# A change to a kernel

A Trainium2 kernel in raw Bass. Each change is traced through the code before it is run; then its result is given, and at the end why.

## The inputs

The reference program's inputs, by name, type and shape:

~~~text
x: float32 [16, 128, 128]
ctx_1024: float32 [16, 128, 128]
mask_BxSxS_ik0: int32 [16, 128, 128]
mask_BxSxS2_if1: int32 [16, 128, 128]
L0_xattn_sa_wq: float32 [128, 128]
L0_xattn_sa_bq: float32 [128]
L0_xattn_sa_wk: float32 [128, 128]
L0_xattn_sa_bk: float32 [128]
L0_xattn_sa_wv: float32 [128, 128]
L0_xattn_sa_bv: float32 [128]
L0_xattn_sa_wo: float32 [128, 128]
L0_xattn_sa_bo: float32 [128]
L0_xattn_ca_wq: float32 [128, 128]
L0_xattn_ca_bq: float32 [128]
L0_xattn_ca_wk: float32 [128, 128]
L0_xattn_ca_bk: float32 [128]
L0_xattn_ca_wv: float32 [128, 128]
L0_xattn_ca_bv: float32 [128]
L0_xattn_ca_wo: float32 [128, 128]
L0_xattn_ca_bo: float32 [128]
L0_xattn_r_w: float32 [128, 8]
L0_xattn_r_b: float32 [8]
L0_xattn_e_w1: float32 [8, 128, 512]
L0_xattn_e_b1: float32 [8, 512]
L0_xattn_e_w2: float32 [8, 512, 128]
L0_xattn_e_b2: float32 [8, 128]
L0_xattn_n1_g: float32 [128]
L0_xattn_n1_b: float32 [128]
L0_xattn_n2_g: float32 [128]
L0_xattn_n2_b: float32 [128]
L0_xattn_n3_g: float32 [128]
L0_xattn_n3_b: float32 [128]
L1_xattn_norm1_w: float32 [128]
L1_xattn_norm2_w: float32 [128]
L1_xattn_norm3_w: float32 [128]
L1_xattn_sa_wq: float32 [128, 128]
L1_xattn_sa_wk: float32 [128, 128]
L1_xattn_sa_wv: float32 [128, 128]
L1_xattn_sa_wo: float32 [128, 128]
L1_xattn_ca_wq: float32 [128, 128]
L1_xattn_ca_wk: float32 [128, 128]
L1_xattn_ca_wv: float32 [128, 128]
L1_xattn_ca_wo: float32 [128, 128]
L1_xattn_gate_w: float32 [8, 128]
L1_xattn_exp_w1: float32 [8, 512, 128]
L1_xattn_exp_w2: float32 [8, 128, 512]
L1_xattn_sh_w1: float32 [512, 128]
L1_xattn_sh_w2: float32 [128, 512]
~~~

## The kernel

This version passes the check below. Parts that the changes do not touch are left out, as marked.

~~~python
from contextlib import ExitStack
import concourse.bass as bass
from concourse import mybir
F32 = mybir.dt.float32
BF16 = mybir.dt.bfloat16
I32 = mybir.dt.int32
ALU = mybir.AluOpType
ACT = mybir.ActivationFunctionType
AX = mybir.AxisListType
B, S, D = 16, 128, 128
H, HD = 16, 8
E0, E1, HID = 8, 9, 512
NE = 8
GB = 4
GROUPS = B // GB
T = GB * S
# ... lines 17 to 19 left out
KR = HALF * HD + SR
LSTEPS = 2 * GB
# ... lines 22 to 27 stand in the diff
BIG = 1e30
ROWS = ["sa_bv", "ca_bv", "sa_bo", "ca_bo", "n1_g", "n1_b", "n2_g", "n2_b", "n3_g", "n3_b"]
# ... lines 30 to 32 left out
        self.sem, self.per = sem, per
    def at(self, turn, k):
        return turn * self.per + k
def moe_first(m):
    return sum((E0, E1)[j // 2] for j in range(m))
def moe_pieces(l):
    n = (E0, E1)[l]
    out = [("h", 0, c) for c in range(HC)]
    for e in range(1, n):
        h, y = [("h", e, c) for c in range(HC)], [("y", e - 1, b) for b in range(GB)]
        if l == 0 and e == 2:
            out += [h[0], ("gt",), h[1], ("b2",), h[2], y[0], h[3], *y[1:]]
# ... lines 45 to 64 stand in the diff
               before, out):
    ctx = ExitStack()
    with ctx:
# ... lines 68 to 71 left out
        WA = sb("WA", [128, 16, 128])
# ... lines 73 to 77 left out
        CR = sb("CR", [128, 1])
# ... lines 79 to 82 left out
        ID = sb("ID", [128, 128])
# ... lines 84 to 89 left out
        Xin = sb("Xin", [128, GB, D])
        XFin = sb("XFin", [128, T])
        CF = [sb(f"CF{i}", [128, T]) for i in range(2)]
        X = [sb(f"X{i}", [128, GB, D]) for i in range(2)]
        XA = sb("XA", [128, T])
# ... lines 95 to 101 left out
        KX = [sb(f"KX{i}", [KR, H, S]) for i in range(3)]
# ... lines 103 to 111 left out
        OT = sb("OT", [128, 2, 4, S])
# ... lines 113 to 119 left out
        MV = sb("MV", [128, 2, 2])
        SQ = sb("SQ", [128, D])
        SS = sb("SS", [128, 2])
# ... lines 123 to 127 left out
        JM = sb("JM", [128, GB, 2])
        JS = sb("JS", [128, GB])
        JE = sb("JE", [128, GB])
        JD = sb("JD", [128, 2, GB])
        JT = sb("JT", [128, GB, D])
        HT = sb("HT", [128, 2, HC, T])
        LG = sb("LG", [128, GB, NE])
# ... lines 135 to 143 left out
        G = sb("G", [128, GB, NE])
        GTT = JT[0:NE]
# ... lines 146 to 155 stand in the diff
            return bank[(7, 3)[e % 2]] if m == 3 else bank[7]
        w_in = sig("w_in", 0)
        moe_w = [sig("moe_w0", 0), sig("moe_w1", 0)]
        x_in = sig("x_in", 32)
# ... lines 160 to 162 left out
        out_done = [sig("out_done0", 16), sig("out_done1", 16)]
# ... lines 164 to 168 left out
        N, N0 = STEPS, STEPS // 2
        EX = moe_first(4)
        pk = sig("pk", N)
        pq = sig("pq", N)
        s1 = sig("s1", 4 * N)
        nmt = sig("nmt", N)
        s2 = sig("s2", 4 * N)
        av = sig("av", 4 * N)
        wz = sig("wz", N0)
# ... lines 178 to 186 left out
        jxt = sig("jxt", 2)
        k9 = sig("k9", N)
        va = sig("va", N)
        kb = sig("kb", N)
        mx = sig("mx", 4 * N)
        nm = sig("nm", N)
        ca = sig("ca", N0)
        cw = sig("cw", N0)
# ... lines 195 to 199 left out
        mv = sig("mv", N0)
        ss = sig("ss", N0)
        yn = sig("yn", N)
        lg = sig("lg", 4)
# ... lines 204 to 215 left out
        jm = sig("jm", 2)
        jt = sig("jt", 8)
        js = sig("js", 2)
        jy = sig("jy", 2)
        q9 = sig("q9", N)
        qs = sig("qs", N)
        nmc = sig("nmc", N)
        ce = sig("ce", N0)
        ex = sig("ex", 4 * N)
        otc = sig("otc", N)
        atc = sig("atc", N)
        xtc = sig("xtc", N)
        le = sig("le", 4)
# ... lines 229 to 231 left out
        jxc = sig("jxc", 2)
        x0 = sig("x0", 2)
        ma = sig("ma", 4)
        mz = sig("mz", 4)
        kx = sig("kx", N)
        re = sig("re", N)
        rd = sig("rd", N)
        yg = sig("yg", N0)
        xg = sig("xg", N0)
# ... lines 241 to 248 left out
        def stage(n):
            ph, s = divmod(n, LSTEPS)
# ... lines 251 to 253 left out
        def q_input(n):
            l, g, a, b = stage(n)
            return tok([[XFin, XB], [XA, XB]][l][a], b)
        def kv_input(n):
            l, g, a, b = stage(n)
# ... lines 259 to 268 stand in the diff
        @block.sync
        def _(sp):
            for g in range(2):
                sp.sem_inc(out_done[g].sem, 16)
            consts = [(WA, att_w), (ID, ident), (HM, hmask), (C64, cols64), (RV, None), (CV, cols),
                      (IDB, identb), (GW, gate_w), (B1, b1c), (B2, b2), (BEF, None)]
            def x_load(g):
                sp.dma_start(Xin[:], x_tok[:, bass.ds(g * GB, GB), :]).then_inc(x_in.sem, 16)
            def xf_load(g):
                sp.dma_start(XFin[:], x_feat[:, bass.ds(g * T, T)]).then_inc(xf_in.sem, 16)
            def c_load(g, half):
                sp.dma_start(CF[half][:], ctx_feat[:, bass.ds(g * T, T)])\
                    .then_inc(c_in[half].sem, 16)
            def m_load(g, a):
                for i, m in enumerate(((m_self, m_selfT), (m_cross, m_crossT))[a]):
                    sp.dma_start(MI[:, i], m[:, bass.ds(g * GB, GB), :]).then_inc(m_in.sem, 16)
            xf_load(0)
            for tile, src in consts:
                if src is None:
# ... lines 288 to 290 left out
                    sp.dma_start(dst, src).then_inc(w_in.sem, 16)
                else:
                    sp.dma_start(tile[:], src).then_inc(w_in.sem, 16)
            for t in KX:
                sp.dma_start(t[KR - SR:KR], shift_ones).then_inc(kx_ones.sem, 16)
            c_load(0, 0)
            x_load(0)
            m_load(0, 0)
            for l, (a, b) in enumerate(((w1_0, w2_0), (w1_1, w2_1))):
                for e in range((E0, E1)[l]):
                    sp.dma_start(W1[l][:, e], a[:, e]).then_inc(moe_w[l].sem, 16)
                    sp.dma_start(W2[l][:, e], b[:, e]).then_inc(moe_w[l].sem, 16)
                if l == 0:
                    c_load(1, 1)
            def turn(it, more):
                group = 2 * it
                sp.wait_ge(x0.sem, x0.at(it, 1))
                x_load(group + 1)
                sp.wait_ge(pk.sem, pk.at(it, GB))
                sp.wait_ge(pq.sem, pq.at(it, GB))
                xf_load(group + 1)
                sp.wait_ge(mz.sem, mz.at(it, 1))
# ... lines 313 to 323 stand in the diff
                    sp.wait_ge(mz.sem, mz.at(it, 4))
                    m_load(group + 2, 0)
                    sp.wait_ge(pk.sem, pk.at(it, 3 * LSTEPS))
                    c_load(group + 2, 0)
                    sp.wait_ge(pk.sem, pk.at(it, 4 * LSTEPS))
                    c_load(group + 3, 1)
                for g in range(2):
                    sp.wait_ge(acc.sem, acc.at(it, moe_first(3 + g)))
                    sp.dma_start(out[:, bass.ds((group + g) * GB, GB), :], X[g][:])\
                        .then_inc(out_done[g].sem, 16)
            with sp.Fori(0, TURNS - 1) as it:
                turn(it, True)
            turn(TURNS - 1, False)
            for g in range(2):
                sp.wait_ge(out_done[g].sem, out_done[g].at(TURNS, 16))
        N_CONST = 11
        @block.tensor
        def _(pe):
# ... lines 342 to 345 left out
            with pe.Fori(0, TURNS) as it:
# ... lines 347 to 349 left out
                def proj_kv(n):
# ... lines 351 to 354 left out
                        pe.wait_ge(c_in[g].sem, c_in[g].at(it, 16))
                    if l == 1 and a == 0 and b == 0:
# ... lines 357 to 364 stand in the diff
                                  kv_input(n), start=True, stop=True)
                    pe.matmul(PV, kv_input(n), WA[:, w + 2, :], start=True, stop=True)\
                        .then_inc(pk.sem, 1)
# ... lines 368 to 374 stand in the diff
                    w = w_of(n)
                    for h in range(2):
                        mm = pe.matmul(PQ[:, h * S:(h + 1) * S], WA[:, w, h * 64:h * 64 + 64],
                                       q_input(n), start=True, stop=True)
                    mm.then_inc(pq.sem, 1)
                def scores1(n, g):
                    l, gr_, a, b = stage(n)
                    if g == 0:
                        pe.wait_ge(kb.sem, kb.at(it, n + 1))
                        pe.wait_ge(qs.sem, qs.at(it, n + 1))
# ... lines 385 to 391 stand in the diff
                    if l:
                        pe.matmul(o[:], IDB[:],
                                  MA[gr_][:, 2 * a, b:b + 1, :].broadcast_to((128, 4, S)),
                                  start=True, stop=False, skip_group_check=True)
                    pe.matmul(o[:], QS[n % 4][:, g // 2, :], KB[n % 2][:, 4 * g:4 * g + 4, :],
# ... lines 397 to 412 stand in the diff
                    mm.then_inc(nmt.sem, 1)
                def scores2(n, g):
                    l, gr_, a, b = stage(n)
                    q = 4 * n + g
# ... lines 417 to 423 stand in the diff
                    if l:
                        pe.matmul(o[:], IDB[:],
                                  MA[gr_][:, 2 * a + 1, b:b + 1, :].broadcast_to((128, 4, S)),
                                  start=True, stop=False, skip_group_check=True)
                    for j in range(4):
                        mm = pe.matmul(o[:, j * S:(j + 1) * S], KX[n % 3][:, 4 * g + j, :],
                                       Q9[n % 4][:, g // 2, :], start=not l, stop=True,
                                       skip_group_check=True)
                    mm.then_inc(s2.sem, 1)
                def values(n, g):
                    pe.wait_ge(ex.sem, ex.at(it, 4 * n + g + 1))
                    if g == 0:
                        pe.wait_ge(va.sem, va.at(it, n + 1))
                        if n:
                            pe.wait_ge(otc.sem, otc.at(it, n))
                    for j in range(4):
                        mm = pe.matmul(OB[32 * j:32 * j + HD + 1, g * S:(g + 1) * S],
                                       VA[n % 4][:, 4 * g + j, :], PT[:, g, j, :],
                                       start=True, stop=True, skip_group_check=True)
                    mm.then_inc(av.sem, 1)
                def masked_values(n):
# ... lines 445 to 453 stand in the diff
                              VA[n % 4][:].rearrange("p h d -> p (h d)"), start=True, stop=True)\
                        .then_inc(wz.sem, 1)
                def token_major(n):
                    pe.wait_ge(otc.sem, otc.at(it, n + 1))
                    if n:
                        pe.wait_ge(rr.sem, rr.at(it, n))
                    for g in range(4):
                        mm = pe.transpose(TB[:, g * 128:(g + 1) * 128], OT[:, n % 2, g, :], ID[:])
# ... lines 462 to 468 stand in the diff
                    pe.transpose(MB[:, 0:128], AN[:, n % 2, :], ID[:]).then_inc(ant.sem, 1)
                def out_proj(n):
                    pe.wait_ge(atc.sem, atc.at(it, n + 1))
                    pe.matmul(TB[:, 0:128], AT[:, n % 2, :], WA[:, w_of(n) + 3, :],
# ... lines 473 to 488 stand in the diff
                    if m < 2:
                        pe.wait_ge(moe_w[0].sem, 16 * 2 * E0)
                    else:
# ... lines 492 to 501 stand in the diff
                    mm.then_inc(lgt.sem, 1)
                    if m == 3:
                        pe.wait_ge(mx.sem, mx.at(it, 4 * N))
                        pe.wait_ge(ex.sem, ex.at(it, 4 * N))
                        pe.wait_ge(otc.sem, otc.at(it, N))
                        pe.wait_ge(rr.sem, rr.at(it, N))
                def hidden(m, e, c):
                    l, g = divmod(m, 2)
# ... lines 510 to 516 left out
                def expert_out(m, e, b):
                    l, g = divmod(m, 2)
                    if b == 0:
                        sig_, at = hidden_done(m, HC * (e + 1))
                        pe.wait_ge(sig_.sem, sig_.at(it, at))
                        if e == 0:
                            pe.wait_ge(lg.sem, lg.at(it, m + 1))
# ... lines 524 to 529 left out
                    for c in range(HC):
                        mm = pe.matmul(y_bank(m, e)[:, b * 128:(b + 1) * 128],
# ... lines 532 to 534 left out
                    if b == GB - 1:
                        mm.then_inc(yt.sem, 1)
                def gates_back(m):
                    pe.wait_ge(gg.sem, gg.at(it, m + 1))
                    pe.wait_ge(acc.sem, acc.at(it, moe_first(m) + 1))
                    for b in range(GB):
                        mm = pe.transpose(bank[7][0:NE, b * 128:(b + 1) * 128], G[:, b, :], ID[:])
                    mm.then_inc(gtt.sem, 1)
                def gates_b2(m):
                    pe.wait_ge(gtc.sem, gtc.at(it, m + 1))
                    for b in range(GB):
                        mm = pe.matmul(bank[7][:, b * 128:(b + 1) * 128], GTT[:, b, :], B2[:],
                                       start=True, stop=True)
                    mm.then_inc(b2t.sem, 1)
                def experts(ps):
                    for m, kind, *at in ps:
                        if kind == "lg":
                            logits(m)
                        elif kind == "h":
                            hidden(m, *at)
                        elif kind == "y":
                            expert_out(m, *at)
                        elif kind == "gt":
# ... lines 558 to 620 stand in the diff
        def _(act):
            act.wait_ge(w_in.sem, 16 * N_CONST)
            act.wait_ge(c_zero.sem, 1)
            for a in range(2):
                for h in range(2):
                    act.activation(QB[:, 2 * a + h:2 * a + h + 1], C64[:, 4 * a + h:4 * a + h + 1],
                                   ACT.Copy, scale=SCALE).then_inc(c_qb.sem, 1)
            act.activation(CR[:], col("norm1_w"), ACT.Copy, scale=float(D) ** 0.5)\
                .then_inc(c_qb.sem, 1)
            act.wait_ge(c_qb.sem, 5)
            with act.Fori(0, TURNS) as it:
                def queries(n):
                    l, g, a, b = stage(n)
                    act.wait_ge(pq.sem, pq.at(it, n + 1))
                    if l == 0:
                        for h in range(2):
                            i = act.activation(Q9[n % 4][0:64, h, :], PQ[:, h * S:(h + 1) * S],
                                               ACT.Identity, scale=SCALE,
                                               bias=QB[:, 2 * a + h:2 * a + h + 1])
                    else:
                        i = act.activation(Q9[n % 4][0:64, :, :].rearrange("p h t -> p (h t)"), PQ,
                                           ACT.Copy, scale=SCALE)
                    i.then_inc(q9.sem, 1)
                    act.wait_ge(q9.sem, q9.at(it, n + 1))
                    act.activation(QS[n % 4][0:64, :, :], Q9[n % 4][0:64, :, :], ACT.Copy)\
                        .then_inc(qs.sem, 1)
                def exps(n, g):
                    act.wait_ge(s2.sem, s2.at(it, 4 * n + g + 1))
                    act.activation(PT[:, g], s2_bank(n, g)[:], ACT.Exp).then_inc(ex.sem, 1)
                def shift_copy(n):
                    act.wait_ge(nmt.sem, nmt.at(it, n + 1))
                    act.activation(Q9[n % 4][64:96, :, :],
                                   MB[0:SR, 0:2 * S].rearrange("p (h t) -> p h t", h=2),
                                   ACT.Copy).then_inc(nmc.sem, 1)
                    if n >= N0:
                        act.wait_ge(ca.sem, ca.at(it, n - N0 + 1))
                        act.activation(CE[:, n % 2], CA[:, n % 2], ACT.Exp).then_inc(ce.sem, 1)
                def values_copy(n):
                    act.wait_ge(av.sem, av.at(it, 4 * n + 4))
                    act.activation(OT[:, n % 2].rearrange("p g t -> p (g t)"), OB[:],
                                   ACT.Copy).then_inc(otc.sem, 1)
                def heads_copy(n):
                    act.wait_ge(ant.sem, ant.at(it, n + 1))
                    act.activation(AT[:, n % 2, :], MB[:, 0:128], ACT.Copy).then_inc(atc.sem, 1)
                def norm_scale(n):
                    l, g, a, b = stage(n)
                    name = [["n1", "n2"], ["norm2", "norm3"]][l][a]
                    act.wait_ge(xtt.sem, xtt.at(it, n + 1))
                    act.activation(tok((XB, XC[g])[a], b), MB[:, 0:128], ACT.Identity,
                                   scale=col(name + ("_w" if l else "_g")),
                                   bias=0.0 if l else col(name + "_b")).then_inc(xtc.sem, 1)
                def experts(ps):
                    for m, kind, *at in ps:
                        if kind == "le":
                            act.wait_ge(lz.sem, lz.at(it, m + 1))
                            act.activation(LE[:], LZ[:], ACT.Exp).then_inc(le.sem, 1)
                        elif kind == "gt":
                            act.wait_ge(gtt.sem, gtt.at(it, m + 1))
                            act.activation(GTT[:].rearrange("p b t -> p (b t)"), bank[7][0:NE, :],
                                           ACT.Copy).then_inc(gtc.sem, 1)
                        elif kind == "h":
# ... lines 682 to 685 left out
                                               bias=B1[:, e, c:c + 1]).then_inc(hr.sem, 1)
# ... lines 687 to 729 stand in the diff
            dve.memset(NM[:], 0.0)
# ... lines 731 to 742 left out
            dve.tensor_tensor(BS[:, 0], row("n1_b"), row("ca_bo"), ALU.add).then_inc(c_bs.sem, 1)
            dve.tensor_copy(BS[:, 1], row("n2_b")).then_inc(c_bs.sem, 1)
            with dve.Fori(0, TURNS) as it:
                def keys_values(n):
# ... lines 747 to 765 left out
                def keys_bf16(n):
                    dve.wait_ge(kx.sem, kx.at(it, n + 1))
                    dve.tensor_copy(KB[n % 2][0:64], KX[n % 3][0:64]).then_inc(kb.sem, 1)
                def row_max(n, g):
                    dve.wait_ge(s1.sem, s1.at(it, 4 * n + g + 1))
                    dve.tensor_reduce(MX[:, n % 2, 4 * g:4 * g + 4],
                                      s1_bank(n, g)[:].rearrange("p (j k) -> p j k", j=4),
                                      AX.X, ALU.max).then_inc(mx.sem, 1)
                def shift(n):
# ... lines 775 to 786 left out
                def masked_sum(n):
                    m = n - N0
                    dve.wait_ge(wz.sem, wz.at(it, m + 1))
                    dve.wait_ge(ce.sem, ce.at(it, m + 1))
                    c = CE[:, n % 2].rearrange("p (h o) -> p h o", o=1)\
                        .broadcast_to((128, H, HD + 1))
                    dve.tensor_tensor(CW[:, n % 2],
                                      PB[:, 0:H * (HD + 1)].rearrange("p (h d) -> p h d", h=H),
                                      c, ALU.mult).then_inc(cw.sem, 1)
                def normalise(n):
# ... lines 797 to 811 left out
                def residual(n):
                    l, g, a, b = stage(n)
                    dve.wait_ge(zo.sem, zo.at(it, n + 1))
                    if l == 0:
# ... lines 816 to 819 left out
                        slot = n % 2
# ... lines 821 to 834 left out
                def norm_out(n):
# ... lines 836 to 846 left out
                def mask_floor(g):
# ... lines 848 to 862 left out
                def junction_stats(m):
                    dve.wait_ge(acc.sem, acc.at(it, moe_first(m + 1)))
                    for b in range(GB):
                        i = dve.bn_stats(JB[:, b], X[m][:, b])
                    i.then_inc(jb.sem, 1)
                    dve.wait_ge(jb.sem, jb.at(it, m + 1))
                    dve.tensor_copy(TICK[:, 2:3], JB[:, 0, 0:1])
                    for b in range(GB):
                        i = dve.bn_aggr(JM[:, b], JB[:, b])
                    i.then_inc(jm.sem, 1)
                def junction_norm(m):
# ... lines 874 to 887 left out
                def junction_rms(m):
                    dve.wait_ge(jd.sem, jd.at(it, 2 * m + 2))
                    dve.wait_ge(js.sem, js.at(it, m + 1))
                    dve.tensor_tensor(JT[:], X[m][:], per_batch(JD[:, 1]), ALU.mult)\
                        .then_inc(jy.sem, 1)
                def rank(m):
# ... lines 894 to 903 left out
                    for b in range(GB):
                        other = LG[:, b:b + 1, :].broadcast_to((128, NE, NE))
                        own = LG[:, b, :].rearrange("p (i o) -> p i o", o=1)\
# ... lines 907 to 935 left out
                def add_expert(m, e):
# ... lines 937 to 945 left out
                    if e == NE:
                        dve.scalar_tensor_tensor(X[g][:].rearrange("p b d -> p (b d)"), y[:], 0.5,
                                                 X[g][:].rearrange("p b d -> p (b d)"), ALU.mult,
                                                 ALU.add).then_inc(acc.sem, 1)
                        return
                    for b in range(GB):
                        i = dve.scalar_tensor_tensor(
                            X[g][:, b], y[:, b * 128:(b + 1) * 128], G[:, b, e:e + 1],
                            X[g][:, b], ALU.mult, ALU.add)
                    i.then_inc(acc.sem, 1)
                def experts(ps):
                    for m, kind, *at in ps:
                        if kind == "lg":
                            rank(m)
                        elif kind == "le":
                            gates(m)
                        elif kind == "h" and m >= 2:
# ... lines 963 to 965 left out
                            dve.scalar_tensor_tensor(HT[:, e % 2, c, :], HT[:, e % 2, c, :], 1.0,
                                                     h_bank(m, c)[:], ALU.add, ALU.mult)\
# ... lines 968 to 970 left out
                        elif kind == "b2":
                            dve.wait_ge(b2t.sem, b2t.at(it, m + 1))
                            dve.wait_ge(acc.sem, acc.at(it, moe_first(m) + 1))
# ... lines 974 to 1029 stand in the diff
            pool.memset(EXPN[:, 0:1], -0.5)
            pool.memset(EXPN[:, 1:2], EPS)
# ... lines 1032 to 1034 left out
            with pool.Fori(0, TURNS) as it:
                def spread(n):
# ... lines 1037 to 1048 left out
                def inverse_root(src, eps, n):
                    slot = n % 2
                    pool.tensor_tensor(RE[:, slot:slot + 1], src, EXPN[:, eps:eps + 1], ALU.add)\
                        .then_inc(re.sem, 1)
                    pool.wait_ge(re.sem, re.at(it, n + 1))
                    pool.tensor_tensor(RD[:, slot:slot + 1], RE[:, slot:slot + 1], EXPN[:, 0:1],
                                       ALU.pow).then_inc(rd.sem, 1)
                def junction_root(src, eps, m, k):
                    pool.tensor_tensor(JE[:], src, EXPN[:, eps:eps + 1].broadcast_to((128, GB)),
                                       ALU.add).then_inc(je.sem, 1)
                    pool.wait_ge(je.sem, je.at(it, 2 * m + k + 1))
                    pool.tensor_tensor(JD[:, k], JE[:], EXPN[:, 0:1].broadcast_to((128, GB)),
                                       ALU.pow).then_inc(jd.sem, 1)
                def affine(n):
                    l, g, a, b = stage(n)
                    pool.wait_ge(yn.sem, yn.at(it, n + 1))
                    pool.tensor_tensor(YG[:], YN[:, n % 2], row(("n1_g", "n2_g")[a]), ALU.mult)\
                        .then_inc(yg.sem, 1)
                    pool.wait_ge(yg.sem, yg.at(it, n + 1))
                    pool.tensor_tensor(X[g][:, b], YG[:], BS[:, a], ALU.add).then_inc(xg.sem, 1)
                def group_masks(g, a):
                    pool.wait_ge(m_in.sem, m_in.at(it, 32 * (2 * g + a + 1)))
                    pool.tensor_tensor(TICK[:, 0:1], EXPN[:, 0:1], EXPN[:, 0:1], ALU.mult)
                    pool.tensor_scalar(MA[g][:, 2 * a:2 * a + 2].rearrange("p m b t -> p (m b t)"),
                                       MI[:].rearrange("p m b t -> p (m b t)"), 0.0, -BIG,
                                       ALU.is_equal, ALU.mult).then_inc(ma.sem, 1)
# ... lines 1075 to 1111 stand in the diff
    import concourse.bacc as bacc
    from concourse.bass_utils import run_bass_kernel_spmd as run
# ... lines 1114 to 1163 left out
~~~

## The check

Each version is built for the chip and then run in the instruction-level simulator with its race detector on. The run must end, and the outputs must be finite and agree with the reference within bounds. A version can fail by a data race, a semaphore race, a deadlock, NaN or inf, wrong values, a read of memory that it has not written, or a refusal by the build. The simulator fills memory that was never written with NaN and refuses most reads of bytes that still belong to an earlier tile. The race detector takes semaphore waits and drains, with what follows from them, as order. Queue order serves between TensorE's matmuls and transposes, except in the row-tile case below; on another engine it does not order a compute instruction's write after an earlier compute instruction's read, whatever the distance. It also counts as data races, when nothing orders them, two engines on one PSUM bank and 32-partition quadrant, reads included; two matmuls from different row tiles of one tiling mode into one bank and quadrant; and two Pool instructions in which different Q7 cores both read or both write the same 16 partitions, the cores being counted from each operand's start partition. A wait on an engine's compute instruction covers its earlier compute instructions. Most reads of SBUF or PSUM bytes last written under another tensor's name are refused, padding included.

## Change 1, to the kernel above

~~~diff
--- before.py
+++ after.py
@@ -22,6 +22,8 @@
 PHASES = 4
 STEPS = PHASES * LSTEPS
 TURNS = GROUPS // 2
+SLOTS = 4
+L0_SLOTS = 11
 SCALE = float(HD) ** -0.5
 EPS = 1e-5
 NEG = -65504.0
@@ -45,20 +47,18 @@
         else:
             out += [p for pair in zip(h, y) for p in pair]
     return out + [("y", n - 1, b) for b in range(GB)]
-FILL = (2, 2, 2, 2, 2, 1, 1, 1, 1)
-SPREAD = 27
-def moe_plan(l):
-    pieces, plan = moe_pieces(l), {}
-    at = 0
-    for i, k in enumerate(FILL):
-        plan["fill", i] = pieces[at:at + k]
-        at += k
-    plan["fill", 0] = [("lg",)] + plan["fill", 0]
-    plan["fill", 3] = plan["fill", 3] + [("le",)]
-    rest = pieces[at:]
-    for i in range(SPREAD):
-        lo, hi = (len(rest) * j // SPREAD for j in (i, i + 1))
-        plan[i // 4, i % 4] = rest[lo:hi]
+def moe_slots(m):
+    first = SLOTS * (LSTEPS * (m + 1) + 1) + SLOTS - 1
+    return first, (L0_SLOTS if m < 2 else SLOTS * (STEPS + 2) - first)
+def moe_plan():
+    plan = {}
+    for m in range(3):
+        ps = moe_pieces(m // 2)
+        first, count = moe_slots(m)
+        for i in range(count):
+            lo, hi = (len(ps) * j // count for j in (i, i + 1))
+            own = [("lg",)] * (i == 0) + ps[lo:hi] + [("le",)] * (i == 1)
+            plan[first + i] = [(m, *x) for x in own]
     return plan
 def two_layers(nc, x_tok, x_feat, ctx_feat, m_self, m_selfT, m_cross, m_crossT, att_w, w1_0, w2_0,
                w1_1, w2_1, gate_w, rows, cols, cols64, b1c, b2, ident, identb, hmask, shift_ones,
@@ -146,10 +146,11 @@
         bank = [ctx.enter_context(nc.psum_tensor(f"bank{i}", [128, 512], F32)) for i in range(8)]
         OB, TB, MB, PB = bank[2:6]
         PK, PV, PQ = PB[0:64, 0:256], PB[:, 256:384], PB[0:64, 0:256]
+        S1_TWO, S2_TWO = LSTEPS + 2, LSTEPS + 1
         def s1_bank(n, g):
-            return bank[0] if n >= LSTEPS else bank[(0, 7)[g % 2]]
+            return bank[(0, 7)[g % 2]] if n < S1_TWO else bank[0]
         def s2_bank(n, g):
-            return bank[1] if n >= LSTEPS else bank[(1, 6)[g % 2]]
+            return bank[(1, 6)[g % 2]] if n < S2_TWO else bank[1]
         def h_bank(m, c):
             return bank[(6, 0, 1, 2)[c]] if m == 3 else bank[6]
         def y_bank(m, e):
@@ -259,10 +260,11 @@
             return tok(CF[g] if a else [XFin, XA][l], b)
         def hidden_done(m, k):
             return (hr, HC * E0 * (m % 2) + k) if m < 2 else (hs, HC * E1 * (m % 2) + k)
-        plans = [moe_plan(l) for l in range(2)]
-        def pieces(ph, *slot):
-            m = ph - 1
-            return [] if m < 0 else [(m, *p) for p in plans[m // 2].get(slot, ())]
+        plan = moe_plan()
+        def pieces(n, g):
+            return plan.get(SLOTS * n + g, ())
+        def ends(n):
+            return [m for m in range(2) if (sum(moe_slots(m)) - 1) // SLOTS == n]
         alone = [(3, "lg"), (3, *moe_pieces(1)[0]), (3, *moe_pieces(1)[1]), (3, "le"),
                  *((3, *p) for p in moe_pieces(1)[2:])]
         block = ctx.enter_context(nc.Block())
@@ -313,11 +315,12 @@
                 m_load(group, 1)
                 sp.wait_ge(mz.sem, mz.at(it, 2))
                 m_load(group + 1, 0)
+                if more:
+                    sp.wait_ge(x0.sem, x0.at(it, 2))
+                    x_load(group + 2)
                 sp.wait_ge(mz.sem, mz.at(it, 3))
                 m_load(group + 1, 1)
                 if more:
-                    sp.wait_ge(x0.sem, x0.at(it, 2))
-                    x_load(group + 2)
                     sp.wait_ge(pk.sem, pk.at(it, LSTEPS + GB))
                     sp.wait_ge(pq.sem, pq.at(it, LSTEPS + GB))
                     xf_load(group + 2)
@@ -357,8 +360,6 @@
                         pe.wait_ge(jxc.sem, jxc.at(it, g + 1))
                     if n:
                         pe.wait_ge(qs.sem, qs.at(it, n))
-                    if n == 3 * LSTEPS:
-                        pe.wait_ge(cw.sem, cw.at(it, LSTEPS))
                     w = w_of(n)
                     for h in range(2):
                         pe.matmul(PK[:, h * S:(h + 1) * S], WA[:, w + 1, h * 64:h * 64 + 64],
@@ -368,7 +369,7 @@
                 def proj_q(n):
                     l, g, a, b = stage(n)
                     pe.wait_ge(va.sem, va.at(it, n + 1))
-                    if l == 1 and n % LSTEPS >= 2:
+                    if n - 2 >= N0:
                         pe.wait_ge(cw.sem, cw.at(it, n - 2 - N0 + 1))
                     if a == 1:
                         pe.wait_ge(xtc.sem, xtc.at(it, n - GB + 1))
@@ -385,7 +386,7 @@
                         if n == 2 * LSTEPS or n == 3 * LSTEPS:
                             pe.wait_ge(ma.sem, ma.at(it, 2 * gr_ + 2))
                     q = 4 * n + g
-                    free = q if n >= LSTEPS else q - 1
+                    free = q if n >= S1_TWO else q - 1
                     if free > 0:
                         pe.wait_ge(mx.sem, mx.at(it, free))
                     o = s1_bank(n, g)
@@ -397,16 +398,11 @@
                               start=not l, stop=True, skip_group_check=True).then_inc(s1.sem, 1)
                 def shift_rows(n):
                     pe.wait_ge(nm.sem, nm.at(it, n + 1))
-                    ph, s = divmod(n, LSTEPS)
-                    if s == 0 and ph == 1:
-                        pe.wait_ge(xtc.sem, xtc.at(it, n))
-                    if s == 0 and ph >= 2:
-                        pe.wait_ge(jxc.sem, jxc.at(it, ph - 1))
-                    if s == 1:
-                        pe.wait_ge(nmc.sem, nmc.at(it, n))
-                    if s == 2:
-                        pe.wait_ge(atc.sem, atc.at(it, n - 1))
-                    if s >= 3:
+                    if n == 1:
+                        pe.wait_ge(nmc.sem, nmc.at(it, 1))
+                    if n == 2:
+                        pe.wait_ge(atc.sem, atc.at(it, 1))
+                    if n >= 3:
                         pe.wait_ge(xtc.sem, xtc.at(it, n - 2))
                     for h in range(2):
                         mm = pe.transpose(MB[0:SR, h * S:(h + 1) * S], NM[:, n % 2, h, :], ID[:])
@@ -417,7 +413,7 @@
                     if g == 0:
                         pe.wait_ge(kx.sem, kx.at(it, n + 1))
                         pe.wait_ge(nmc.sem, nmc.at(it, n + 1))
-                    free = q if n >= LSTEPS else q - 1
+                    free = q if n >= S2_TWO else q - 1
                     if free > 0:
                         pe.wait_ge(ex.sem, ex.at(it, free))
                     o = s2_bank(n, g)
@@ -445,9 +441,8 @@
                     l, g, a, b = stage(n)
                     if a == 0 and b == 0:
                         pe.wait_ge(mz.sem, mz.at(it, 2 * g + 2))
-                    end = (n // LSTEPS + 1) * LSTEPS
-                    pe.wait_ge(va.sem, va.at(it, min(n + 3, end)))
-                    pe.wait_ge(qs.sem, qs.at(it, min(n + 2, end)))
+                    pe.wait_ge(va.sem, va.at(it, min(n + 3, N)))
+                    pe.wait_ge(qs.sem, qs.at(it, min(n + 2, N)))
                     if n > N0:
                         pe.wait_ge(cw.sem, cw.at(it, n - N0))
                     pe.matmul(PB[:, 0:H * (HD + 1)], MZ[g][:, a, b, :],
@@ -462,7 +457,7 @@
                     mm.then_inc(ott.sem, 1)
                 def heads_back(n):
                     pe.wait_ge(an.sem, an.at(it, n + 1))
-                    if (n + 1) % LSTEPS:
+                    if n + 1 < N:
                         pe.wait_ge(nmc.sem, nmc.at(it, n + 2))
                     else:
                         pe.wait_ge(xtc.sem, xtc.at(it, n - 1))
@@ -473,16 +468,15 @@
                               start=True, stop=True).then_inc(zo.sem, 1)
                 def feature_major(n):
                     pe.wait_ge(yn.sem, yn.at(it, n + 1))
-                    if (n + 1) % LSTEPS:
+                    if n + 1 < N:
                         pe.wait_ge(atc.sem, atc.at(it, n + 2))
                     else:
                         pe.wait_ge(xtc.sem, xtc.at(it, n))
                     pe.transpose(MB[:, 0:128], YN[:, n % 2, :], ID[:]).then_inc(xtt.sem, 1)
                 def layer_input(m):
                     pe.wait_ge(jy.sem, jy.at(it, m + 1))
-                    pe.wait_ge(xtc.sem, xtc.at(it, (m + 2) * LSTEPS))
                     for b in range(GB):
-                        mm = pe.transpose(MB[:, b * 128:(b + 1) * 128], JT[:, b, :], ID[:])
+                        mm = pe.transpose(bank[6][:, b * 128:(b + 1) * 128], JT[:, b, :], ID[:])
                     mm.then_inc(jxt.sem, 1)
                 def logits(m):
                     l, g = divmod(m, 2)
@@ -492,10 +486,12 @@
                         pe.wait_ge(moe_w[1].sem, 16 * 2 * E1)
                     pe.wait_ge(xtc.sem, xtc.at(it, (m + 1) * LSTEPS))
                     if m == 0:
-                        pe.wait_ge(mx.sem, mx.at(it, 4 * LSTEPS))
-                        pe.wait_ge(ex.sem, ex.at(it, 4 * LSTEPS))
+                        pe.wait_ge(mx.sem, mx.at(it, 4 * S1_TWO))
+                        pe.wait_ge(ex.sem, ex.at(it, 4 * S2_TWO))
                     else:
                         pe.wait_ge(acc.sem, acc.at(it, moe_first(m)))
+                    if m in (1, 2):
+                        pe.wait_ge(jxc.sem, jxc.at(it, m))
                     for b in range(GB):
                         mm = pe.matmul(bank[7][:, b * NE:(b + 1) * NE], tok(XC[g], b), GW[:, l, :],
                                        start=True, stop=True)
@@ -558,63 +554,59 @@
                             gates_back(m)
                         elif kind == "b2":
                             gates_b2(m)
-                for ph in range(PHASES):
-                    n0 = ph * LSTEPS
-                    for i, (f, n) in enumerate(((proj_kv, n0), (proj_q, n0), (proj_kv, n0 + 1),
-                                                (proj_q, n0 + 1), (proj_kv, n0 + 2))):
-                        f(n)
-                        experts(pieces(ph, "fill", i))
-                    for g in range(4):
-                        scores1(n0, g)
-                        experts(pieces(ph, "fill", 5 + g))
-                    shift_rows(n0)
-                    for s in range(LSTEPS + 2):
-                        n = n0 + s
-                        on, more, last = s < LSTEPS, s < LSTEPS - 1, 1 <= s <= LSTEPS
-                        l = n0 // N0
-                        if more:
-                            scores1(n + 1, 0)
-                        if last:
-                            token_major(n - 1)
-                        if on:
-                            scores2(n, 0)
-                        if more:
-                            scores1(n + 1, 1)
-                        experts(pieces(ph, s, 0))
-                        if last:
-                            heads_back(n - 1)
-                        if on:
-                            if l:
-                                masked_values(n)
-                            scores2(n, 1)
-                            values(n, 0)
-                        if more:
-                            scores1(n + 1, 2)
-                        experts(pieces(ph, s, 1))
-                        if last:
-                            out_proj(n - 1)
-                        if s >= 2:
-                            feature_major(n - 2)
-                        if on:
-                            scores2(n, 2)
-                            values(n, 1)
-                        if more:
-                            scores1(n + 1, 3)
-                        experts(pieces(ph, s, 2))
-                        if s + 2 < LSTEPS:
-                            proj_q(n + 2)
-                        if on:
-                            scores2(n, 3)
-                            values(n, 2)
-                        if s + 3 < LSTEPS:
-                            proj_kv(n + 3)
-                        experts(pieces(ph, s, 3))
-                        if more:
-                            shift_rows(n + 1)
-                        if on:
-                            values(n, 3)
-                    if ph in (1, 2):
-                        layer_input(ph - 1)
+                proj_kv(0)
+                proj_q(0)
+                proj_kv(1)
+                proj_q(1)
+                proj_kv(2)
+                for g in range(4):
+                    scores1(0, g)
+                shift_rows(0)
+                for n in range(N + 2):
+                    on, more, last = n < N, n + 1 < N, 1 <= n <= N
+                    if more:
+                        scores1(n + 1, 0)
+                    if last:
+                        token_major(n - 1)
+                    if on:
+                        scores2(n, 0)
+                    if more:
+                        scores1(n + 1, 1)
+                    experts(pieces(n, 0))
+                    if last:
+                        heads_back(n - 1)
+                    if on:
+                        if n >= N0:
+                            masked_values(n)
+                        scores2(n, 1)
+                        values(n, 0)
+                    if more:
+                        scores1(n + 1, 2)
+                    experts(pieces(n, 1))
+                    if last:
+                        out_proj(n - 1)
+                    if n >= 2:
+                        feature_major(n - 2)
+                    if on:
+                        scores2(n, 2)
+                        values(n, 1)
+                    if more:
+                        scores1(n + 1, 3)
+                    experts(pieces(n, 2))
+                    for m in ends(n - 1):
+                        layer_input(m)
+                    if n + 2 < N:
+                        proj_q(n + 2)
+                    if on:
+                        scores2(n, 3)
+                        values(n, 2)
+                    if n + 3 < N:
+                        proj_kv(n + 3)
+                    experts(pieces(n, 3))
+                    if more:
+                        shift_rows(n + 1)
+                    if on:
+                        values(n, 3)
                 experts(alone)
                 pe.wait_ge(acc.sem, acc.at(it, EX))
         @block.scalar
@@ -687,43 +679,37 @@
                             else:
                                 act.activation(HT[:, e % 2, c, :], h_bank(m, c)[:], ACT.Tanh,
                                                scale=0.5).then_inc(th.sem, 1)
-                for ph in range(PHASES):
-                    n0 = ph * LSTEPS
-                    for i in range(5):
-                        if i in (1, 3):
-                            queries(n0 + i // 2)
-                        experts(pieces(ph, "fill", i))
-                    for g in range(4):
-                        experts(pieces(ph, "fill", 5 + g))
-                    shift_copy(n0)
-                    for s in range(LSTEPS + 2):
-                        n = n0 + s
-                        on, more, last = s < LSTEPS, s < LSTEPS - 1, 1 <= s <= LSTEPS
-                        if last:
-                            values_copy(n - 1)
-                        if on:
-                            exps(n, 0)
-                        experts(pieces(ph, s, 0))
-                        if last:
-                            heads_copy(n - 1)
-                        if on:
-                            exps(n, 1)
-                        experts(pieces(ph, s, 1))
-                        if s >= 2:
-                            norm_scale(n - 2)
-                        if on:
-                            exps(n, 2)
-                        experts(pieces(ph, s, 2))
-                        if s + 2 < LSTEPS:
-                            queries(n + 2)
-                        if on:
-                            exps(n, 3)
-                        experts(pieces(ph, s, 3))
-                        if more:
-                            shift_copy(n + 1)
-                    if ph in (1, 2):
-                        act.wait_ge(jxt.sem, jxt.at(it, ph))
-                        act.activation(XA[:], MB[:], ACT.Copy, scale=CR[:]).then_inc(jxc.sem, 1)
+                queries(0)
+                queries(1)
+                shift_copy(0)
+                for n in range(N + 2):
+                    on, more, last = n < N, n + 1 < N, 1 <= n <= N
+                    if last:
+                        values_copy(n - 1)
+                    if on:
+                        exps(n, 0)
+                    experts(pieces(n, 0))
+                    if last:
+                        heads_copy(n - 1)
+                    if on:
+                        exps(n, 1)
+                    experts(pieces(n, 1))
+                    if n >= 2:
+                        norm_scale(n - 2)
+                    if on:
+                        exps(n, 2)
+                    experts(pieces(n, 2))
+                    for m in ends(n - 1):
+                        act.wait_ge(jxt.sem, jxt.at(it, m + 1))
+                        act.activation(XA[:], bank[6][:], ACT.Copy, scale=CR[:])\
+                            .then_inc(jxc.sem, 1)
+                    if n + 2 < N:
+                        queries(n + 2)
+                    if on:
+                        exps(n, 3)
+                    experts(pieces(n, 3))
+                    if more:
+                        shift_copy(n + 1)
                 experts(alone)
         @block.vector
         def _(dve):
@@ -974,56 +960,51 @@
                             x = X[m][:].rearrange("p b d -> p (b d)")
                             dve.tensor_tensor(x, bank[7][:], x, ALU.add).then_inc(xb2.sem, 1)
                             dve.wait_ge(xb2.sem, xb2.at(it, m + 1))
-                for ph in range(PHASES):
-                    n0 = ph * LSTEPS
-                    l, grp = divmod(ph, 2)
-                    if l:
-                        dve.wait_ge(ma.sem, ma.at(it, 2 * grp + 2))
-                        mask_floor(grp)
-                    keys_values(n0)
-                    experts(pieces(ph, "fill", 0))
-                    experts(pieces(ph, "fill", 1))
-                    keys_values(n0 + 1)
-                    experts(pieces(ph, "fill", 2))
-                    experts(pieces(ph, "fill", 3))
-                    keys_bf16(n0)
-                    keys_values(n0 + 2)
-                    experts(pieces(ph, "fill", 4))
-                    for g in range(4):
-                        row_max(n0, g)
-                        experts(pieces(ph, "fill", 5 + g))
-                    shift(n0)
-                    keys_bf16(n0 + 1)
-                    for s in range(LSTEPS + 2):
-                        n = n0 + s
-                        on, more, last = s < LSTEPS, s < LSTEPS - 1, 1 <= s <= LSTEPS
-                        if more:
-                            row_max(n + 1, 0)
-                        if last:
-                            normalise(n - 1)
-                        if more:
-                            row_max(n + 1, 1)
-                        experts(pieces(ph, s, 0))
-                        if on and l:
-                            masked_sum(n)
-                        if s >= 2:
-                            norm_out(n - 2)
-                        if more:
-                            row_max(n + 1, 2)
-                        experts(pieces(ph, s, 1))
-                        if last:
-                            residual(n - 1)
-                        if more:
-                            row_max(n + 1, 3)
-                            shift(n + 1)
-                        experts(pieces(ph, s, 2))
-                        if s + 3 < LSTEPS:
-                            keys_values(n + 3)
-                        if s + 2 < LSTEPS:
-                            keys_bf16(n + 2)
-                        experts(pieces(ph, s, 3))
-                        if ph in (1, 2) and s >= LSTEPS - 1:
-                            (junction_stats, junction_norm, junction_rms)[s - LSTEPS + 1](ph - 1)
+                keys_values(0)
+                keys_values(1)
+                keys_bf16(0)
+                keys_values(2)
+                for g in range(4):
+                    row_max(0, g)
+                shift(0)
+                keys_bf16(1)
+                for n in range(N + 2):
+                    on, more, last = n < N, n + 1 < N, 1 <= n <= N
+                    if more:
+                        row_max(n + 1, 0)
+                    if last:
+                        normalise(n - 1)
+                    if more:
+                        row_max(n + 1, 1)
+                    experts(pieces(n, 0))
+                    for m in ends(n - 1):
+                        junction_rms(m)
+                    if N0 <= n < N:
+                        masked_sum(n)
+                    if n >= 2:
+                        norm_out(n - 2)
+                    if more:
+                        row_max(n + 1, 2)
+                    experts(pieces(n, 1))
+                    if last:
+                        residual(n - 1)
+                    if more:
+                        row_max(n + 1, 3)
+                        if n + 1 in (2 * LSTEPS, 3 * LSTEPS):
+                            grp = (n + 1) // LSTEPS % 2
+                            dve.wait_ge(ma.sem, ma.at(it, 2 * grp + 2))
+                            mask_floor(grp)
+                        shift(n + 1)
+                    experts(pieces(n, 2))
+                    for m in ends(n):
+                        junction_stats(m)
+                    if n + 3 < N:
+                        keys_values(n + 3)
+                    if n + 2 < N:
+                        keys_bf16(n + 2)
+                    experts(pieces(n, 3))
+                    for m in ends(n):
+                        junction_norm(m)
                 experts(alone)
         @block.gpsimd
         def _(pool):
@@ -1075,37 +1056,38 @@
                     pool.tensor_scalar(MZ[g][:, a], MI[:, 1], 0.0, 1.0,
                                        ALU.is_equal, ALU.mult).then_inc(mz.sem, 1)
                 bo = row("sa_bo").rearrange("p (o d) -> p o d", o=1).broadcast_to((128, GB, D))
-                for ph in range(PHASES):
-                    n0 = ph * LSTEPS
-                    l, grp = divmod(ph, 2)
-                    spread(n0)
-                    if l == 0:
-                        pool.wait_ge(x_in.sem, x_in.at(it, 16 * (grp + 1)))
-                        pool.wait_ge(out_done[grp].sem, out_done[grp].at(it, 16))
-                        pool.tensor_tensor(X[grp][:], Xin[:], bo, ALU.add).then_inc(x0.sem, 1)
-                    spread(n0 + 1)
-                    for s in range(LSTEPS + 2):
-                        n = n0 + s
-                        if s == LSTEPS and ph in (1, 2):
-                            pool.wait_ge(jm.sem, jm.at(it, ph))
-                            junction_root(JM[:, :, 1], 1, ph - 1, 0)
-                        if s + 2 < LSTEPS:
-                            spread(n + 2)
-                        if l == 0 and s >= 2:
-                            affine(n - 2)
-                        if 1 <= s <= LSTEPS:
-                            m = n - 1
-                            if l == 0:
-                                pool.wait_ge(mv.sem, mv.at(it, m + 1))
-                                inverse_root(MV[:, m % 2, 1:2], 1, m)
-                            else:
-                                pool.wait_ge(ss.sem, ss.at(it, m - N0 + 1))
-                                inverse_root(SS[:, m % 2:m % 2 + 1], 2, m)
-                        if s == LSTEPS and ph in (1, 2):
-                            pool.wait_ge(js.sem, js.at(it, ph))
-                            junction_root(JS[:], 2, ph - 1, 1)
-                        if s in (GB, GB + 2) and l == 0:
-                            group_masks(grp, (s - GB) // 2)
+                def layer0_input(g):
+                    pool.wait_ge(x_in.sem, x_in.at(it, 16 * (g + 1)))
+                    pool.wait_ge(out_done[g].sem, out_done[g].at(it, 16))
+                    pool.tensor_tensor(X[g][:], Xin[:], bo, ALU.add).then_inc(x0.sem, 1)
+                spread(0)
+                spread(1)
+                layer0_input(0)
+                for n in range(N + 2):
+                    for m in ends(n - 1):
+                        pool.wait_ge(js.sem, js.at(it, m + 1))
+                        junction_root(JS[:], 2, m, 1)
+                    if n + 2 < N:
+                        spread(n + 2)
+                    if 2 <= n < N0 + 2:
+                        affine(n - 2)
+                    if 1 <= n <= N:
+                        k = n - 1
+                        if k < N0:
+                            pool.wait_ge(mv.sem, mv.at(it, k + 1))
+                            inverse_root(MV[:, k % 2, 1:2], 1, k)
+                        else:
+                            pool.wait_ge(ss.sem, ss.at(it, k - N0 + 1))
+                            inverse_root(SS[:, k % 2:k % 2 + 1], 2, k)
+                    for m in ends(n):
+                        pool.wait_ge(jm.sem, jm.at(it, m + 1))
+                        junction_root(JM[:, :, 1], 1, m, 0)
+                    if n in (2, 4):
+                        group_masks(0, n // 2 - 1)
+                    if n == 5:
+                        layer0_input(1)
+                    if n in (8, 10):
+                        group_masks(1, n // 2 - 4)
 def kernel(**inputs):
     import ml_dtypes
     import numpy as np
~~~

### Trace

1. The hunks in the diff's order:
- Constants: `SLOTS = 4`, `L0_SLOTS = 11`.
- `moe_plan` is keyed by the flat slot `4*n + g`, with "lg" put before slot 0's pieces and "le" after slot 1's.
- `s1_bank`/`s2_bank`: two banks for n < 10 and n < 9, then bank 0 or bank 1 alone.
- `pieces`, `ends`: look up slots and end steps.
- SP: `x_load(group + 2)` moves ahead of the wait on `mz` 3.
- PE waits: `proj_kv`, `proj_q`, `shift_rows`, `masked_values`, `heads_back` and `feature_major` lose their phase boundaries. `layer_input` goes from MB to bank 6. `logits` gets new limits and a `jxc` wait.
- PE, ACT, DVE and Pool loops: one pipeline over n = 0..33. Junction work goes to steps `ends(n)` and `ends(n - 1)`. `mask_floor` goes before `shift(n + 1)`, and group masks to Pool steps 2, 4, 8, 10.

2. Numbers. LSTEPS = 8, N = 32, N0 = 16, TURNS = 2. `first` is 39, 71, 103 for m = 0, 1, 2, and the counts are 11, 11, 4*34 - 103 = 33. So m = 0 runs from (9,3) to (12,1), m = 1 from (17,3) to (20,1), and m = 2 from (25,3) to (33,3). `ends(12) = [0]`, `ends(20) = [1]`.

3. Banks 7 and 6 against scores. At slot (9,3) PE has issued `scores1(10, *)` on bank 0 and `scores2(9, 0..3)` on bank 1. The last score in bank 7 is n = 9, in bank 6 n = 8. `logits(0)` waits `mx` 40 and `ex` 36, exactly those reads. At q = 40 `free = 40` covers both older banks. Closed by the two waits.

4. MB without phases. At step n PE runs `heads_back(n-1)`, `feature_major(n-2)`, `shift_rows(n+1)`. Middle trip n = 13: `heads_back(12)` waits `nmc` 14 (copy of shift 13), `feature_major(11)` waits `atc` 13, `shift_rows(14)` waits `xtc` 12 (`norm_scale(11)`). Start: `shift_rows(1)` waits `nmc` 1, `shift_rows(2)` waits `atc` 1. End: `heads_back(31)` waits `xtc` 30, `feature_major(30)` waits `atc` 32, `feature_major(31)` waits `xtc` 31. Each waits for the read before it.

5. PB. Before `masked_values(n)` the last write is `proj_kv(n+2)`, covered by `va` n+3. After it, `proj_q(n+2)` waits `cw` n - 16 + 1, the matching `masked_sum`. `proj_kv(n+3)` then waits `qs` n+3. The removed wait at n = 24 is not needed, since `proj_q(23)` at step 21 already waits `cw` 6, the matching `masked_sum(21)`, and PE issues `proj_kv(24)` after it. n = 31 uses `min(..., N)`. No gap.

6. Bank 6 for `layer_input`. PE issues it at steps 13 and 21 after `jy`. Bank 6's last expert reads are the `hr` activations, which `expert_out` waited for through `hidden_done`. ACT waits `jxt`, and `logits(1)`, `logits(2)` wait `jxc` before the next `hidden`. XA is rewritten at step 21 after the reads of n = 16..19, and `jxt` covers those earlier matmuls. `proj_kv(16)` and `proj_kv(24)` wait `jxc`. Holds.

7. Junction cycle at step 12. DVE `junction_stats(0)` precedes `keys_values(15)`. Pool does `spread(14)`, `affine(10)`, `inverse_root(11)`, then waits `jm`. DVE `junction_norm` comes last in step 12, and Pool takes `js` first in step 13. `junction_rms` is at DVE step 13, before PE needs `jy`. No cycle on the printed lines.

8. SP. `x_load(group+2)` waits `x0` 2, given at Pool step 5, and `mz` 3 comes at step 8. The load of mask (1,0) is issued before that wait, and Pool's step 5 needs only `x_in` 32, issued earlier. No cycle.

9. The contents of the expert slots. For l = 0, `moe_pieces` gives 4 "h" for expert 0, 8 for e = 1, 10 for e = 2, 8 each for e = 3..7 and 4 final "y": 4 + 8 + 10 + 40 + 4 = 66. With 11 slots each takes 6.
- Slot 0 (9,3): lg, h(0,0..3), h(1,0), y(0,0).
- Slot 1 (10,0): `lo = 6`, `hi = 12`: h(1,1), y(0,1), h(1,2), y(0,2), h(1,3), y(0,3), then `[("le",)] * (i == 1)`.

Does "le" come too late? `gates(m)` runs on DVE at kind "le". `add_expert(m, 0)` multiplies y by `G[:, b, e:e + 1]`, and expert 0's last output is y(0,3), whose matmul increments `yt`.

10. Old placement, for comparison. FILL put pieces 0..7 in fills 0..3, with "le" after fill 3, that is after y(0,1). So `gates` preceded y(0,3), piece 11. In the new slot 1 y(0,3) precedes "le". For m = 2, 72 pieces over 33 slots put "le" after piece 3, and `alone` places it after two pieces. Only m = 0 and m = 1 are inverted.

11. What the inversion does. The DVE dispatch of "y" and the head of `add_expert` are left out. PE's `gates_back` waits `acc` at `moe_first(m) + 1` before expert 1's outputs, and `junction_stats` relies on `acc` 8 at the last y, so the accumulation belongs at the y pieces. DVE is one in-order queue, so `add_expert(0, 0)` is reached before `gates(0)`, the writer of G. PE takes `gg` as the sign that G is ready. The Trainium skill's VectorE page says that a same-engine read-after-write needs a semaphore, so a `gg` wait before the first gate read is the natural form. That wait would need `gg` 1, whose increment stands later in the same queue, and DVE would stop for ever at step 10. PE would then stop on `mx` or `acc`, ACT and Pool behind it. If the wait sits at the end of `gates` instead, `add_expert` reads G never written in turn 0, which shows as an unwritten read or NaN.

12. Remaining places. `mask_floor` at n+1 = 16 and 24 waits `ma` 2 and 4, given at Pool steps 4 and 10. Turn 2's MA writes follow `affine(0)`, which waits on this turn's `yn`. Neither adds a fault.

13. Weighing. The reversed order of expert 0's accumulation and the gates is certain from the plan arithmetic, at step 10 of the first turn. The forecast is a hang on a gate semaphore that the same DVE queue would raise later. A read of unwritten G is the second possibility, depending on unseen lines.

Verdict before the run: it deadlocks (chance of passing: 4 in 100).

### Result

The version deadlocked.

~~~text
DeadlockException: Deadlock detected!
simulate(): machine quiescent with 8 timeline(s) still parked — deadlock:
  Core 0: DVE waits for an instruction of its own.
  The program has branches, so an instruction said to be still to come may never run.
  Core 0: DVE is stuck at I-6763 (EventSemaphore, just before kernel.py:938): gg (Sem154) is 0 and must be >= 1. DVE I-6776 (TensorScalarPtr, kernel.py:920) would add 1, but comes 9 instructions after this wait, on the same engine; 3 more instructions would add to it.
  Core 0: PE is stuck at I-9268 (FusedRegOps, just before kernel.py:537): gg (Sem154) is 0 and must be >= 1. DVE I-6776 (TensorScalarPtr, kernel.py:920) would add 1, but comes 9 instructions after I-6763, where DVE is stuck; 3 more instructions would add to it.
  Core 0: PL is stuck at I-8795 (TensorTensor, kernel.py:1046): yn (Sem146) is 8 and must be >= 9. DVE I-6385 (TensorScalarPtr, kernel.py:827) adds 1 on each pass of its loop, and DVE is stuck in that loop at I-6763; 31 more instructions would add to it.
  Core 0: SP is stuck at I-133 (DMACopy, kernel.py:286): mz (Sem179) is 3 and must be >= 4. PL I-8588 (TensorScalarPtr, kernel.py:1056) adds 1 on each pass of its loop, and PL is stuck in that loop at I-8795; 3 more instructions would add to it.
  Core 0: ACT is stuck at I-4983 (Activation, kernel.py:671): gtt (Sem127) is 0 and must be >= 1. PE I-1219 (Matmult, kernel.py:537) would add 1, but comes 4 instructions after I-9268, where PE is stuck; 1 m
~~~

## Trying a fix

Steps 9 to 11 found it: DVE waits for `gg` (Sem154) at I-6763, nine instructions ahead of its own I-6776. The repair puts "le" before slot 1's pieces; the one line mends m = 1 too, and `alone` already has that order.

~~~diff
--- before.py
+++ after.py
@@ -58,5 +58,5 @@
         for i in range(count):
             lo, hi = (len(ps) * j // count for j in (i, i + 1))
-            own = [("lg",)] * (i == 0) + ps[lo:hi] + [("le",)] * (i == 1)
+            own = [("lg",)] * (i == 0) + [("le",)] * (i == 1) + ps[lo:hi]
             plan[first + i] = [(m, *x) for x in own]
     return plan
~~~

`gates` now precedes y(0,3) in the DVE queue. It needs only the `le` increment from ACT, whose `lz` wait is met by `rank` one slot earlier, so no new cycle appears. Expert 0's sum then releases `gates_back` in slot 2. The piece counts stay the same. The remaining risk is a race or stall at the removed phase boundaries or the junctions, in left-out lines that the deadlock hid; the printed waits look sufficient. Chance of passing: 80 in 100.

The patched version passed the check.

The run confirms that "le" ahead of slot 1's pieces ends the deadlock and that the merged pipeline passes; the patched version was not run on a chip. The patch cures the order, adds no wait and gives up no part of the change. That `gates` "needs only the `le` increment from ACT" rests partly on left-out lines. For m = 2, "le" merely moves ahead of two pieces.

## Why change 1 failed

The Trainium skill says that VectorE's queue is strict FIFO, so a wait there cannot be met by a later instruction of the same queue. Before the change, "le" after fill 3 kept `gates` ahead of expert 0's last output in that queue. A chip would hang as well (not run).

The trace in hindsight. The forecast was right. Steps 9 and 10 decided it, by counting the pieces and placing "le" behind y(0,3); step 11 followed that order to the DVE queue.

Step 11 is false in "PE would then stop on `mx` or `acc`, ACT and Pool behind it". PE stops on `gg` in `gates_back`: `scores1(11, 2)` needs `mx` 46, which DVE had supplied through `row_max(11, 1)`, and the `gg` wait stands before the `acc` wait. Pool is held by `yn`, which DVE raises, not by PE.

Step 8 is inexact in "Pool's step 5 needs only `x_in` 32": `layer0_input(1)` also waits on `out_done[1]`. SP raises that at its start and by the store at the end of the turn before, so the finding of no cycle stands, and the patched version ran to its end.

The `gg` wait ahead of the gate read in steps 11 and 13 was a guess at left-out lines. The first result confirms it and removes the alternative of an unwritten read of G.

To carry over. When work pieces are regrouped into larger slots, recount which pieces now precede a producer step that they need. An in-order engine that waits for a count which only its own later increment can complete never goes on.
